# A change to a kernel

A Trainium2 kernel in raw Bass. Each change is traced through the code before it is run; then its result is given, and at the end why.

## The inputs

From the reference program:

~~~python
kernel_name = 'mk_hybrid_d1_jaxref_r4_d95e26'
~~~

The reference program's inputs, by name, type and shape:

~~~text
L0_attn_a_x: float32 [4, 1024, 256]
L0_attn_a_W1: float32 [256, 768]
L0_attn_a_b1: float32 [768]
L0_attn_a_Wp: float32 [256, 256]
L0_attn_a_bp: float32 [256]
L0_attn_b_Wq: float32 [256, 256]
L0_attn_b_Wk: float32 [256, 256]
L0_attn_b_Wv: float32 [256, 256]
L0_attn_b_Wo: float32 [256, 256]
L0_attn_b_last_k_init: float32 [63, 16, 16]
L0_attn_b_last_v_init: float32 [63, 16, 16]
L0_ffn_w_gate: int32 [768, 256]
L0_ffn_w_up: int32 [768, 256]
L0_ffn_w_down: int32 [256, 768]
~~~

## The kernel

This version passes the check below. Parts that the changes do not touch are left out, as marked.

~~~python
from contextlib import ExitStack
import numpy as np
import concourse.bass as bass
from concourse import mybir
P = 128
B, S, E = 4, 1024, 256
HEADS, DH = 16, 16
GROUPS, HG = 4, 4
W = 64
HIDDEN = 768
NT = S // P
HALF = S // 2
KPAD = W + S + W
SP_ROWS = 6 * DH
# ... lines 15 to 17 left out
M_HID = HIDDEN // P
EPS = 1e-5
QSCALE = 0.25
DEQUANT = float(np.float32(1.0 / 127.0))
MASKED = -1.0e30
RING = 3
V_FIRST = 4
# ... lines 25 to 31 left out
class Plan:
    def __init__(self, causal):
        self.causal = causal
        self.vt = NT if causal else NT + 1
        self.n_j = NT if causal else NT + 1
# ... lines 37 to 39 left out
        self.b_units = [u for j in range(self.n_j) for u in self.units(j, self.b_width(j))]
        self.n_a, self.n_b = len(self.a_units), len(self.b_units)
        self.b_upto = [1 + max(n for n, u in enumerate(self.b_units) if u[0] == j) for j in range(self.n_j)]
        ahead = [0.9 + 0.05 * n for n in range(20)]
        _, self.events = min((self.order(lead) for lead in ahead), key=lambda x: x[0])
        self.ring = [e for e in self.events if e[0] in "QATB"]
        kinds = ["MD" if e[0] in "MD" else e[0] for e in self.events]
        self.nth = {e: kinds[:n].count(kinds[n]) for n, e in enumerate(self.events)}
        self.slot = {e: (n + 2) % RING for n, e in enumerate(self.ring)}
        self.before = {e: self.ring[n - RING] if n >= RING else None for n, e in enumerate(self.ring)}
    def units(self, tile, width):
        per = 4 if width <= 256 else 2 if width <= 512 else 1
# ... lines 52 to 60 left out
    def order(self, lead):
        events = []
# ... lines 63 to 124 left out
        after = 2 if self.causal else 0
# ... lines 126 to 131 left out
        fill = [("P", 0, t) for t in range(V_FIRST, self.vt)]
        fill = [("Q", 1, 0)] + fill[:2] + [("Q", 1, 1)] + fill[2:]
        while a_next < GROUPS * self.n_a or b_next < GROUPS * self.n_b:
# ... lines 135 to 162 left out
            else:
# ... lines 164 to 176 left out
                if kb + 1 in self.b_upto:
# ... lines 178 to 192 stand in the diff
    img_qkv = [nc.dram_tensor(f"img_qkv{a}", [P, 3072], F32, kind="Internal").ap() for a in range(2)]
    img_wp = [nc.dram_tensor(f"img_wp{a}", [P, 1024], F32, kind="Internal").ap() for a in range(2)]
    img_gu = nc.dram_tensor("img_gu", [P, 6144], F32, kind="Internal").ap()
    ones_dram = nc.dram_tensor("ones_dram", [2, HEADS * KPAD], BF16, kind="Internal").ap()
    with ExitStack() as ctx:
# ... lines 198 to 208 left out
        def sem(name):
            return ctx.enter_context(nc.semaphore(name))
        ring = ctx.enter_context(nc.psum_tensor("ring", [P, RING, 2, 512], F32))
        opsum = ctx.enter_context(nc.psum_tensor("opsum", [P, 2, 512], F32))
        X = sb("X", [P, NT, E], F32)
# ... lines 214 to 217 left out
        rest = at("rest", r_xt + 18432 + 4096, [P, 4, HALF], F32)
        wp_sb = at("wp_sb", r_xt + 18432, [P, 2, 512], F32R)
        o_hi = at("o_hi", r_xt + 18432 + 8192, [P, 2, HALF], F32R)
# ... lines 221 to 224 left out
        h_hi = at("h_hi", r_z + 24576, [P, M_HID, S], F32R)
        h_lo = at("h_lo", r_z + 49152, [P, M_HID, S], F32R)
# ... lines 227 to 229 left out
        probs = at("probs", r_p, [P, 2, HG, S], F32)
        q_part = at("q_part", r_p, [P, 2, 3, S], BF16)
        k_part = at("k_part", r_p + 12288, [P, 2, 3, KPAD], BF16)
        gate = at("gate", r_p, [P, 2, HALF], F32)
        hid = at("hid", r_p + 4096, [P, 2, HALF], F32)
# ... lines 235 to 247 left out
        onf = at("onf", r_o + 4096, [P, 2, HALF], F32)
        x_next = at("x_next", r_o, [P, NT, E], F32)
        ident = sb("ident", [P, P], F32)
        ident_b = sb("ident_b", [P, P], BF16)
        mask_a = [sb("mask_a0", [P, P], BF16), sb("mask_a1", [P, P + W], BF16)]
# ... lines 253 to 255 left out
        bias_p = sb("bias_p", [P, E], F32)
        bias_qk = sb("bias_qk", [P, 4], F32)
        bias_q4 = sb("bias_q4", [P, 4], F32)
        v_pre = sb("v_pre", [W, E], F32)
        k_pre = sb("k_pre", [P, 2, 3, W], BF16)
# ... lines 261 to 266 left out
        table = sb("table", [P, 9], F32)
# ... lines 268 to 282 left out
        s_wide = sem("second_part_of_gate_and_up")
        s_wide_dn = sem("second_part_of_down")
        s_dve = sem("dve_setup")
        s_ones = sem("ones_stored")
# ... lines 287 to 293 stand in the diff
                  "v_ready v_done masked direct a_ready a_max t_ready peak_hi peak_done peak_rows "
                  "b_ready exp_done pv_done o_copied sums_out0 sums_out1 rsum_done rsum_back0 rsum_back1 "
# ... lines 296 to 298 left out
        (x_in, qkv_in, wp_in, gu_in, ones_in, kpads, stats_done, aggr_done, std_done, rstd_done, xn_done,
# ... lines 300 to 303 left out
         gu_ready, gate_done, hid_done, h_hi_done, h_lo_done, table_in) = names.values()
        stack_in = (stack0, stack1, stack2)
# ... lines 306 to 334 stand in the diff
        def split_at(n):
# ... lines 336 to 346 left out
        def part_of(n):
            heads, h, which = n // 4, n // 2 % 2, n % 2
            if which == 0:
                return q_part[:, heads, :, HALF * h:HALF * h + HALF]
            return k_part[:, heads, :, cols(h)]
        def proj_bank(t):
            return (ring[:, 2, 0, :], ring[:, 2, 1, :], opsum[:, 0, :])[t % 3]
        def normed(g):
            return osb if g == GROUPS - 1 else onf
# ... lines 356 to 358 left out
        def _(pool):
# ... lines 360 to 377 left out
            pool.memset(table[:], 0.0).then_inc(s_pool, 1)
            for t in (xt_hi, xt_lo):
                for c in (0, W + S):
# ... lines 381 to 440 stand in the diff
                if 2 * base + h:
                    dve.wait_ge(turned, 2 * base + h)
                for t in range(4 * h, 4 * h + 4):
                    dve.tensor_scalar(xn[:, t % 4, :], src[:, t, :], mv[:, t, 0:1], rstd[:, t:t + 1],
                                      ALU.subtract, ALU.mult).then_inc(xn_done, 1)
            def second_part(h, base):
                dve.wait_ge(xhi_done, 2 * base + h + 1)
                dve.tensor_tensor(xt_lo[:, :, cols(h)], ring[:, h, :, :], xt_hi[:, :, cols(h)].bitcast(F32),
                                  ALU.subtract).then_inc(xlo_done, 1)
            def residual(n, t, psum):
                dve.wait_ge(proj_ready, NT * n + t + 1)
                dve.tensor_tensor(X[:, t, :], X[:, t, :], psum[:, 0:E], ALU.add).then_inc(res_done, 1)
            def parts(a, n):
# ... lines 454 to 459 left out
                dve.wait_ge(part_rest, 8 * a + n + 1)
                dve.tensor_copy(part[:, 1, :], rest[:, n % 4, :]).then_inc(part_mid, 1)
            def attention(a):
                plan = PLANS[a]
# ... lines 464 to 471 stand in the diff
                        i, h, heads, _ = unit = plan.a_units[k]
                        dve.wait_ge(a_ready, A_BASE[a] + g * plan.n_a + k + 1)
# ... lines 474 to 495 left out
                    elif kind == "D":
                        dve.wait_ge(pv_done, V_BASE[a] + plan.n_j * g + plan.last[k] + 1)
                        dve.wait_ge(on_f, NORMED * a + plan.nth["M", g - 1, k] + 1)
                        dve.stream_shuffle(osb[:, k, :], opsum[:, k, :], [1] * 32).then_inc(bcast_done, 1)
                        dve.wait_ge(bcast_done, NORMED * a + plan.nth[e] + 1)
                        dve.reciprocal(osb[:, k, :], osb[:, k, :]).then_inc(direct, 1)
# ... lines 502 to 518 stand in the diff
                    dve.wait_ge(gate_done, 12 * a + k + 1)
                    if k >= 2:
                        dve.wait_ge(h_lo_done, 12 * a + k - 1)
                    dve.scalar_tensor_tensor(out=hid[:, k % 2, :], in0=ring[:, GU_SLOT[k], 1, :],
# ... lines 523 to 556 stand in the diff
                for t in range(NT):
                    dve.bn_stats(stats[:, t, :], x_next[:, t, :]).then_inc(stats_done, 1)
                    dve.wait_ge(stats_done, t + 1)
                    dve.bn_aggr(mv[:, t, :], stats[:, t, :]).then_inc(aggr_done, 1)
            stats_first()
            for n, (_, _, ints) in enumerate(weights):
# ... lines 563 to 567 left out
                src, hi, lo = split_at(n)
                dve.wait_ge(s_first, n + 1)
                if n >= 2:
                    dve.wait_ge(s_img[n % 2], stored_before(n))
# ... lines 572 to 583 stand in the diff
            dve.wait_ge(s_wide_dn, 1)
            dve.tensor_reduce(second[:, 0:1], opsum[:, 0, 0:2 * P], AX.X, ALU.max).then_inc(s_wide, 1)
# ... lines 586 to 609 left out
            dve.tensor_tensor(bias_p[:], bias_p[:], ring[:, 2, 0, 0:E], ALU.add).then_inc(s_bias, 1)
            dve.wait_ge(s_bias, 3)
            for i in range(2):
# ... lines 613 to 624 stand in the diff
                act.wait_ge(s_raw[n], 16)
# ... lines 626 to 630 left out
            def root(h, base):
                act.wait_ge(aggr_done, NT * base + 4 * h + 4)
                act.activation(std[:, 4 * h:4 * h + 4], mv[:, 4 * h:4 * h + 4, 1], ACT.Sqrt,
                               bias=EPS).then_inc(std_done, 1)
            def first_of_turned(h, base):
# ... lines 636 to 646 stand in the diff
                               opsum[rows, t % 2, 0:E].rearrange("p (h d) -> p h d", d=DH),
                               ACT.Copy).then_inc(v_done, 1)
            def attention(a):
                plan = PLANS[a]
                for e in plan.events:
# ... lines 652 to 654 left out
                    elif kind == "Q":
                        for which in range(2):
                            n = 8 * a + 4 * g + 2 * k + which
                            m = 2 * g + which
                            act.wait_ge(qk_ready, n + 1)
                            if n >= 2:
# ... lines 661 to 673 stand in the diff
                        jt, h, heads, _ = unit = plan.b_units[k]
                        j = g * plan.n_j + jt
# ... lines 676 to 682 left out
                        act.activation(probs[:, j % 2, h:h + heads, 0:w], heads_of(plan.slot[e], unit, w),
                                       ACT.Exp).then_inc(exp_done, 1)
                    elif kind == "C":
# ... lines 686 to 695 stand in the diff
                        act.wait_ge(on_f, NORMED * a + plan.nth[mult] + 1)
                        if 4 * a + g:
# ... lines 698 to 706 stand in the diff
                def first_part(k):
                    n, m = divmod(k, M_HID)
                    act.wait_ge(hid_done, 12 * a + k + 1)
                    act.activation(h_hi[:, m, HALF * n:HALF * n + HALF], hid[:, k % 2, :],
# ... lines 711 to 717 stand in the diff
                    act.activation(gate[:, k % 2, :], ring[:, GU_SLOT[k], 0, :], ACT.Silu,
                                   scale=DEQUANT).then_inc(gate_done, 1)
# ... lines 720 to 743 stand in the diff
                for tt in range(4):
                    pe.wait_ge(xn_done, NT * base + 4 * h + tt + 1)
                    for k in range(2):
                        last = pe.transpose(ring[:, h, k, P * tt:P * tt + P], xn[:, tt, P * k:P * k + P],
                                            ident[:])
# ... lines 749 to 756 stand in the diff
                    for k in range(2):
                        hi = w_qkv[:, 512 * k + P * m:512 * k + P * m + P]
                        lo = w_qkv[:, 1024 + 512 * k + P * m:1024 + 512 * k + P * m + P]
                        pe.matmul(dst, hi, xt_hi[:, k, cols(n)], start=(k == 0), stop=False)
                        pe.matmul(dst, hi, xt_lo[:, k, cols(n)], start=False, stop=False)
# ... lines 762 to 768 stand in the diff
                for k in range(2):
                    wv = w_qkv[:, 2048 + 512 * k:2048 + 512 * k + 512]
                    pe.matmul(dst, xt_hi[:, k, c:c + P], wv[:, 0:E], start=(k == 0), stop=False)
                    pe.matmul(dst, xt_hi[:, k, c:c + P], wv[:, E:2 * E], start=False, stop=False)
                    last = pe.matmul(dst, xt_lo[:, k, c:c + P], wv[:, 0:E], start=False, stop=(k == 1))
                last.then_inc(v_ready, 1)
            def project(a, t):
# ... lines 776 to 782 left out
                for k in range(2):
                    hi, lo = on_hi[:, k, P * t:P * t + P], on_lo[:, k, P * t:P * t + P]
                    pe.matmul(dst, hi, wp_sb[:, k, 0:E], start=(k == 0), stop=False)
                    pe.matmul(dst, hi, wp_sb[:, k, E:2 * E], start=False, stop=False)
                    last = pe.matmul(dst, lo, wp_sb[:, k, 0:E], start=False, stop=(k == 1))
# ... lines 788 to 795 stand in the diff
                    if plan.before[e]:
# ... lines 797 to 802 left out
                def masks(slot, unit, width, mask):
                    _, _, heads, per = unit
                    w = mask.shape[-1]
                    together = 2 if per == 256 else 1
                    for n in range(0, heads, together):
                        dst = flat(slot)[:, per * n:per * (n + together)]
                        dst = dst.rearrange("p (h c) -> p h c", h=together)[:, :, width - w:width]
                        last = pe.matmul(dst, ident_b[:], mask[:, None, :].to_broadcast([P, together, w]),
                                         start=False, stop=True, skip_group_check=True)
                    return last
                for e in plan.events:
                    kind, g, k = e
# ... lines 815 to 826 stand in the diff
                            pe.wait_ge(stack_in[0], 192 * (a + 1))
                        if g == 0 and i == 4 and h0 == 0:
                            pe.wait_ge(stack_in[1], 192 * (a + 1))
                        if g == 2 and k == 0:
# ... lines 831 to 837 stand in the diff
                                d = min(512, w - c)
# ... lines 839 to 845 stand in the diff
                        pe.transpose(ring[0:32, plan.slot[e], 0, 0:P], peak[:, g % 2, :],
                                     ident[:]).then_inc(t_ready, 1)
                    elif kind == "B":
                        if k == 0:
                            pe.wait_ge(peak_rows, 32 * (4 * a + g + 1))
                            if g == 0:
                                pe.wait_ge(ones_in, 16 * (a + 1))
                        slot_free(e)
# ... lines 854 to 876 stand in the diff
                            pe.wait_ge(v_done, VT_BASE[a] + a + VT[a])
                        q0, q1 = plan.queries(k)
                        for bank in range(2):
                            c0, c1 = max(q0, 512 * bank), min(q1, 512 * bank + 512)
                            if c0 >= c1:
# ... lines 882 to 890 left out
                        last.then_inc(pv_done, 1)
                    elif kind == "O":
                        project(a, k)
# ... lines 894 to 912 stand in the diff
                        for kk in range(2):
                            hi, lo = w_gu_sb[:, 0, kk, f:f + P], w_gu_sb[:, 1, kk, f:f + P]
# ... lines 915 to 920 left out
                def down(t):
# ... lines 922 to 931 left out
                    last.then_inc(proj_ready, 1)
                pe.wait_ge(gu_in, 32 * (a + 1))
# ... lines 934 to 950 stand in the diff
            pe.wait_ge(s_split, 2)
            for k in range(4 * HIDDEN // P):
                lo = st_lo[0][:, P * k:P * k + P]
# ... lines 954 to 962 left out
            for k in range(2 * M_HID):
                lo = w_dn_sb[:, k // 2, E + P * (k % 2):E + P * (k % 2) + P]
                last = pe.matmul(opsum[:, 0, P:2 * P], lo, lo, start=(k == 0), stop=(k == 2 * M_HID - 1))
            last.then_inc(s_wide_dn, 1)
# ... lines 967 to 982 stand in the diff
            out_rows = out.rearrange("b (t p) e -> b p t e", p=P)
            def load(n):
                src, _, ints = weights[n]
# ... lines 986 to 1022 left out
            def load_qkv(a):
                sp.dma_start(w_qkv[:].bitcast(F32), img_qkv[a]).then_inc(qkv_in, 16)
# ... lines 1025 to 1027 left out
            load_qkv(0)
            for n in (4, 5):
# ... lines 1030 to 1057 stand in the diff
                    lo, hi = (0, S) if half is None else (HALF * half, HALF * half + HALF)
                    at_heads = slice(8 * heads, 8 * heads + 8)
                    for blk in range(6):
                        if (Q_PART, K_PART)[which][blk] != part:
                            continue
                        rows = slice(blk, SP_ROWS, 6)
# ... lines 1064 to 1077 stand in the diff
                        sp.wait_ge(peak_done, 4 * a + g + 1)
                        for r in range(2):
# ... lines 1080 to 1089 left out
                    elif kind == "K":
                        sp.wait_ge(on_lo_done, NORMED * a + plan.nth["H", g, k] + 1)
                        rows = slice(64 * (g % 2), 64 * (g % 2) + 64)
                        c = slice(HALF * k, HALF * k + HALF)
                        for dst, src in ((on_hi, o_hi), (on_lo, normed(g))):
                            sp.dma_start(dst[rows, g // 2, c].bitcast(F32),
# ... lines 1096 to 1127 stand in the diff
    import concourse.bacc as bacc
    from concourse.bass_utils import run_bass_kernel_spmd
# ... lines 1130 to 1138 left out
        return rows(np.concatenate([qk, np.asarray(v)], axis=1))
# ... lines 1140 to 1171 left out
~~~

## The check

Each version is built for the chip and then run in the instruction-level simulator with its race detector on. The run must end, and the outputs must be finite and agree with the reference within bounds. A version can fail by a data race, a semaphore race, a deadlock, NaN or inf, wrong values, a read of memory that it has not written, or a refusal by the build. The simulator fills memory that was never written with NaN and refuses most reads of bytes that still belong to an earlier tile.

## Change 1, to the kernel above

~~~diff
--- before.py
+++ after.py
@@ -178,15 +178,16 @@
                     later.append((act + (1.2 if self.causal else 0.1), ("V", gb, j)))
         flush(float("inf"))
         return max(pe, dve, act), events
-PLANS = (Plan(True), Plan(False))
-A_BASE = (0, GROUPS * PLANS[0].n_a)
-B_BASE = (0, GROUPS * PLANS[0].n_b)
-V_BASE = (0, GROUPS * PLANS[0].n_j)
-A_ALL = A_BASE[1] + GROUPS * PLANS[1].n_a
-B_ALL = B_BASE[1] + GROUPS * PLANS[1].n_b
-V_ALL = V_BASE[1] + GROUPS * PLANS[1].n_j
-VT = (NT, NT + 1)
-VT_BASE = (0, NT)
+PLANS = (Plan(True), Plan(False)) * B
+def running(counts):
+    return [sum(counts[:n]) for n in range(len(counts) + 1)]
+A_BASE = running([GROUPS * p.n_a for p in PLANS])
+B_BASE = running([GROUPS * p.n_b for p in PLANS])
+V_BASE = running([GROUPS * p.n_j for p in PLANS])
+MASKED_BASE = running([GROUPS * p.n_j if p.causal else 0 for p in PLANS])
+VT = (NT, NT + 1) * B
+VT_BASE = running(VT)
+LAYERS = 2 * B
 COPIED, NORMED = 2 * GROUPS - 2, 2 * GROUPS
 GU_SLOT = (0, 2, 0, 2, 1, 0, 2, 1, 0, 2, 1, 0)
 def layers_kernel(nc, x, att_a, att_b, b_qk, b_v, wp_a, wp_b, b_p, w_gu, w_dn, k_init, v_init, out):
@@ -287,7 +288,6 @@
         arrived = sem("engines_arrived")
         go_on = {n: sem(f"go_on_{n}") for n in ("pool", "dve", "act", "pe")}
         out_stored = sem("out_stored")
-        x_free = sem("x_free")
         names = {}
         for n in ("x_in qkv_in wp_in gu_in ones_in kpads stats_done aggr_done std_done rstd_done xn_done "
                   "turned xhi_done xlo_done qk_ready qk_evac part_hi part_rest part_mid part_lo stack0 stack1 stack2 "
@@ -306,29 +306,11 @@
         sums_out = (sums_out0, sums_out1)
         rsum_back = (rsum_back0, rsum_back1)
         packed = (packed0, packed1)
-        totals = {
-            x_in: 16, qkv_in: 32, wp_in: 32, gu_in: 64, ones_in: 32, kpads: 2,
-            stats_done: 4 * NT, aggr_done: 4 * NT, std_done: 8, rstd_done: 8, xn_done: 4 * NT,
-            turned: 8, xhi_done: 8, xlo_done: 8,
-            qk_ready: 16, qk_evac: 16, part_hi: 16, part_rest: 16, part_mid: 16, part_lo: 16,
-            stack0: 2 * 192, stack1: 2 * 192, stack2: 2 * 192, v_ready: sum(VT), v_done: sum(VT) + 1,
-            masked: V_BASE[1], direct: 4,
-            a_ready: A_ALL, a_max: A_ALL, t_ready: 8, peak_hi: 8, peak_done: 8, peak_rows: 8 * 32,
-            b_ready: B_ALL, exp_done: B_ALL, pv_done: V_ALL,
-            o_copied: 12, sums_out0: 96, sums_out1: 96, rsum_done: 12, rsum_back0: 96, rsum_back1: 96,
-            bcast_done: 16, on_f: 16, on_hi_done: 16, on_lo_done: 16, packed0: 256, packed1: 256, x_bias: 2,
-            proj_ready: 4 * NT, res_done: 4 * NT,
-            gu_ready: 24, gate_done: 24, hid_done: 24, h_hi_done: 24, h_lo_done: 24, table_in: 8,
-        }
-        assert set(totals) == set(names.values())
-        first = {x_in: 16, qkv_in: 16, stats_done: NT, aggr_done: NT, std_done: 2, rstd_done: 2, xn_done: NT,
-                 turned: 2, xhi_done: 2, xlo_done: 2}
-        counted = range(min(s.num for s in totals), max(s.num for s in totals) + 1)
-        assert len(counted) == len(totals)
         weights = [(w_gu, 2 * 2 * HIDDEN, True), (att_a, 2 * 768, False), (att_b, 2 * 768, False),
                    (w_dn, M_HID * 256, True), (wp_a, 2 * 256, False), (wp_b, 2 * 256, False)]
         block = ctx.enter_context(nc.Block())
-        def end_batch(eng, go):
+        next_x = range(1, LAYERS - 1, 2)
+        def set_up(eng, go):
             eng.sem_inc(arrived, 1)
             eng.wait_ge(go, 1)
             eng.sem_clear(go)
@@ -381,60 +363,58 @@
                     pool.memset(t[:, :, c:c + W].bitcast(F32), 0.0).then_inc(s_pool, 1)
             pool.memset(V[:], 1.0).then_inc(s_pool, 1)
             pool.wait_ge(s_dve, 1)
-            end_batch(pool, go_on["pool"])
-            def k_pads():
-                pool.wait_ge(pv_done, V_BASE[1])
-                pool.tensor_copy(k_part[:, :, :, 0:W], k_pre[:]).then_inc(kpads, 1)
-                pool.memset(k_part[:, :, :, W + S:], 0.0).then_inc(kpads, 1)
-            with pool.Fori(0, B):
-                for a in range(2):
-                    for n in range(8):
-                        pool.wait_ge(part_mid, 8 * a + n + 1)
-                        part = part_of(n)
-                        pool.tensor_tensor(part[:, 2, :], rest[:, n % 4, :], part[:, 1, :],
-                                           ALU.subtract).then_inc(part_lo, 1)
-                    if a == 0:
-                        pool.wait_ge(x_free, 1)
-                        pool.tensor_tensor(X[:], x_next[:], bias_p[:, None, :].to_broadcast([P, NT, E]),
-                                           ALU.add).then_inc(x_bias, 1)
-                        pool.sem_clear(x_free)
-                        pool.wait_ge(x_bias, 1)
-                        pool.memset(onf[:], 0.0).then_inc(x_bias, 1)
-                    plan = PLANS[a]
-                    for e in plan.events:
-                        kind, g, k = e
-                        if kind == "H":
-                            pool.wait_ge(on_hi_done, NORMED * a + plan.nth[e] + 1)
-                            o = normed(g)[:, k, :]
-                            pool.tensor_tensor(o.bitcast(F32R), o, o_hi[:, k, :].bitcast(F32),
-                                               ALU.subtract).then_inc(on_lo_done, 1)
-                        elif a == 0 and kind == "B" and k + 1 in plan.b_upto:
-                            j = plan.b_units[k][0]
-                            pool.wait_ge(exp_done, g * plan.n_b + k + 1)
-                            block = probs[:, (g * plan.n_j + j) % 2, :, 0:P]
-                            pool.affine_select(out=block, in_=block, compare_op=ALU.is_ge, fill=0.0, base=0,
-                                               pattern=[[0, HG], [1, P]],
-                                               channel_multiplier=-1).then_inc(masked, 1)
-                    if a == 0:
-                        k_pads()
-                    for k in range(12):
-                        n, m = divmod(k, M_HID)
-                        pool.wait_ge(h_hi_done, 12 * a + k + 1)
-                        c = slice(HALF * n, HALF * n + HALF)
-                        pool.tensor_tensor(h_lo[:, m, c], hid[:, k % 2, :], h_hi[:, m, c].bitcast(F32),
-                                           ALU.subtract).then_inc(h_lo_done, 1)
-                end_batch(pool, go_on["pool"])
+            set_up(pool, go_on["pool"])
+            for a in range(LAYERS):
+                causal = a % 2 == 0
+                for n in range(8):
+                    pool.wait_ge(part_mid, 8 * a + n + 1)
+                    part = part_of(n)
+                    pool.tensor_tensor(part[:, 2, :], rest[:, n % 4, :], part[:, 1, :],
+                                       ALU.subtract).then_inc(part_lo, 1)
+                if causal:
+                    pool.wait_ge(x_in, 8 * a + 16)
+                    pool.wait_ge(out_stored, 16 * a)
+                    pool.tensor_tensor(X[:], x_next[:], bias_p[:, None, :].to_broadcast([P, NT, E]),
+                                       ALU.add).then_inc(x_bias, 1)
+                    pool.wait_ge(x_bias, a + 1)
+                    pool.memset(onf[:], 0.0).then_inc(x_bias, 1)
+                plan = PLANS[a]
+                for e in plan.events:
+                    kind, g, k = e
+                    if kind == "H":
+                        pool.wait_ge(on_hi_done, NORMED * a + plan.nth[e] + 1)
+                        o = normed(g)[:, k, :]
+                        pool.tensor_tensor(o.bitcast(F32R), o, o_hi[:, k, :].bitcast(F32),
+                                           ALU.subtract).then_inc(on_lo_done, 1)
+                    elif causal and kind == "B" and k + 1 in plan.b_upto:
+                        j = plan.b_units[k][0]
+                        pool.wait_ge(exp_done, B_BASE[a] + g * plan.n_b + k + 1)
+                        block = probs[:, (g * plan.n_j + j) % 2, :, 0:P]
+                        pool.affine_select(out=block, in_=block, compare_op=ALU.is_ge, fill=0.0, base=0,
+                                           pattern=[[0, HG], [1, P]],
+                                           channel_multiplier=-1).then_inc(masked, 1)
+                if causal:
+                    pool.wait_ge(pv_done, V_BASE[a + 1])
+                    pool.tensor_copy(k_part[:, :, :, 0:W], k_pre[:]).then_inc(kpads, 1)
+                    pool.memset(k_part[:, :, :, W + S:], 0.0).then_inc(kpads, 1)
+                for k in range(12):
+                    n, m = divmod(k, M_HID)
+                    pool.wait_ge(h_hi_done, 12 * a + k + 1)
+                    c = slice(HALF * n, HALF * n + HALF)
+                    pool.tensor_tensor(h_lo[:, m, c], hid[:, k % 2, :], h_hi[:, m, c].bitcast(F32),
+                                       ALU.subtract).then_inc(h_lo_done, 1)
         @block.vector
         def _(dve):
             def stats_of(n, t):
-                src = x_next if n == 3 else X
-                if n < 3:
+                src = x_next if n % 4 == 3 else X
+                if n % 4 < 3:
                     dve.wait_ge(res_done, NT * n + t + 1)
                 dve.bn_stats(stats[:, t, :], src[:, t, :]).then_inc(stats_done, 1)
-                dve.wait_ge(stats_done, NT * (n % 4) + t + 1)
+                dve.wait_ge(stats_done, NT * (n + 1) + t + 1)
                 dve.bn_aggr(mv[:, t, :], stats[:, t, :]).then_inc(aggr_done, 1)
-            def scale(n, h, base):
-                src = x_next if n == 3 else X
+            def scale(n, h):
+                src = x_next if n % 4 == 3 else X
+                base = n + 1
                 dve.wait_ge(std_done, 2 * base + h + 1)
                 dve.reciprocal(rstd[:, 4 * h:4 * h + 4], std[:, 4 * h:4 * h + 4]).then_inc(rstd_done, 1)
                 dve.wait_ge(rstd_done, 2 * base + h + 1)
@@ -464,8 +444,8 @@
                 for e in plan.events:
                     kind, g, k = e
                     if kind == "Q":
-                        if a == 1 and (g, k) == (0, 1):
-                            second_part(1, 1)
+                        if not plan.causal and (g, k) == (0, 1):
+                            second_part(1, 2 * a)
                         for which in range(2):
                             parts(a, 4 * g + 2 * k + which)
                     elif kind == "A":
@@ -502,17 +482,17 @@
                         dve.wait_ge(direct, 2 * a + k + 1)
                         dve.tensor_tensor(osb[:, k, :], opsum[:, k, :], osb[:, k, :], ALU.mult).then_inc(on_f, 1)
                     elif kind == "O":
-                        if a == 0 and k == 0:
-                            dve.wait_ge(x_bias, 1)
+                        if plan.causal and k == 0:
+                            dve.wait_ge(x_bias, a + 1)
                         residual(2 * a, k, proj_bank(k))
                         stats_of(2 * a, k)
-                scale(2 * a, 0, 2 * a)
+                scale(2 * a, 0)
                 for t in range(4, NT):
                     residual(2 * a, t, proj_bank(t))
                     stats_of(2 * a, t)
                     if t == 5:
-                        second_part(0, 2 * a)
-                scale(2 * a, 1, 2 * a)
+                        second_part(0, 2 * a + 1)
+                scale(2 * a, 1)
             def ffn(a):
                 n = 2 * a + 1
                 for k in range(12):
@@ -523,34 +503,38 @@
                                              scalar=DEQUANT * DEQUANT, in1=gate[:, k % 2, :],
                                              op0=ALU.mult, op1=ALU.mult).then_inc(hid_done, 1)
                     if k == 1:
-                        second_part(1, 2 * a)
+                        second_part(1, 2 * a + 1)
                     if k >= 9:
                         residual(n, k - 9, opsum[:, (k - 9) % 2, :])
-                        if a == 0:
+                        if a % 2 == 0:
                             stats_of(n, k - 9)
-                    if a == 1 and k >= 8:
+                    if a in next_x and k >= 8:
                         if k == 8:
-                            dve.wait_ge(x_in, 16)
+                            dve.wait_ge(x_in, 8 * a + 24)
                         stats_of(n, 2 * (k - 8))
                         stats_of(n, 2 * (k - 8) + 1)
                 residual(n, 3, opsum[:, 1, :])
-                if a == 0:
+                if a % 2 == 0:
                     stats_of(n, 3)
-                scale(n, 0, n)
-                residual(n, 4, opsum[:, 0, :])
-                if a == 0:
+                    scale(n, 0)
+                    residual(n, 4, opsum[:, 0, :])
                     stats_of(n, 4)
-                    second_part(0, n)
+                    second_part(0, n + 1)
                     for t in range(5, NT):
                         residual(n, t, opsum[:, t % 2, :])
                         stats_of(n, t)
-                    scale(n, 1, n)
+                    scale(n, 1)
+                elif a in next_x:
+                    scale(n, 0)
+                    residual(n, 4, opsum[:, 0, :])
+                    second_part(0, n + 1)
+                    scale(n, 1)
+                    residual(n, 5, opsum[:, 1, :])
+                    second_part(1, n + 1)
+                    for t in range(6, NT):
+                        residual(n, t, opsum[:, t % 2, :])
                 else:
-                    second_part(0, n)
-                    scale(n, 1, n)
-                    residual(n, 5, opsum[:, 1, :])
-                    second_part(1, n)
-                    for t in range(6, NT):
+                    for t in range(4, NT):
                         residual(n, t, opsum[:, t % 2, :])
             def stats_first():
                 dve.wait_ge(x_in, 16)
@@ -572,12 +556,12 @@
                     dve.wait_ge(s_wide, 1)
                 dve.tensor_tensor(lo, src, hi.bitcast(F32), ALU.subtract).then_inc(s_split, 1)
                 if n == 0:
-                    scale(3, 0, 0)
+                    scale(-1, 0)
                     dve.wait_ge(s_small, 16 * 6)
                     dve.tensor_copy(bv_all[:], bv_col[:, :, None].to_broadcast([P, 2, P])).then_inc(s_bias, 1)
                 elif n == 1:
                     second_part(0, 0)
-                    scale(3, 1, 0)
+                    scale(-1, 1)
                 elif n == 2:
                     second_part(1, 0)
             dve.wait_ge(s_wide, 1)
@@ -613,12 +597,10 @@
                 dve.wait_ge(s_img[i], 64 * (3, 2)[i])
             dve.wait_ge(s_ones, 32)
             dve.engine_nop().then_inc(s_dve, 1)
-            end_batch(dve, go_on["dve"])
-            with dve.Fori(0, B):
-                for a in range(2):
-                    attention(a)
-                    ffn(a)
-                end_batch(dve, go_on["dve"])
+            set_up(dve, go_on["dve"])
+            for a in range(LAYERS):
+                attention(a)
+                ffn(a)
         @block.scalar
         def _(act):
             def first_of_weights(n):
@@ -636,11 +618,11 @@
                 act.wait_ge(turned, 2 * base + h + 1)
                 act.activation(xt_hi[:, :, cols(h)], ring[:, h, :, :], ACT.Copy).then_inc(xhi_done, 1)
             def load_table(function, n):
-                act.activation(table[:, n:n + 1], table[:, 8:9], function).then_inc(table_in, 1)
+                act.activation(table[:, n % 8:n % 8 + 1], table[:, 8:9], function).then_inc(table_in, 1)
             def value(a, t):
                 act.wait_ge(v_ready, VT_BASE[a] + t + 1)
-                rows = slice(W if a == 1 and t == 0 else 0, P)
-                if a == 1 and t == 0:
+                rows = slice(W if a % 2 and t == 0 else 0, P)
+                if a % 2 and t == 0:
                     act.activation(V[0:W, 0, :, :, 0], v_pre[:].rearrange("p (h d) -> p h d", d=DH),
                                    ACT.Copy).then_inc(v_done, 1)
                 act.activation(V[rows, t, :, :, 0],
@@ -661,13 +643,13 @@
                                 act.wait_ge(part_rest, n - 1)
                                 act.wait_ge(part_hi, n - 1)
                             act.activation(t32[:, n % 2, :], ring[:, plan.slot[e], which, :], ACT.Identity,
-                                           bias=bias_q4[:, m:m + 1] if a == 0 else 0.0,
+                                           bias=bias_q4[:, m:m + 1] if plan.causal else 0.0,
                                            scale=(QSCALE, 1.0)[which]).then_inc(qk_evac, 1)
                             act.wait_ge(qk_evac, n + 1)
                             act.activation(part_of(n - 8 * a)[:, 0, :], t32[:, n % 2, :],
                                            ACT.Copy).then_inc(part_hi, 1)
-                        if a == 1 and (g, k) == (0, 0):
-                            first_of_turned(1, 1)
+                        if not plan.causal and (g, k) == (0, 0):
+                            first_of_turned(1, 2 * a)
                         if (g, k) == (1, 1):
                             load_table(ACT.Exp, 4 * a)
                     elif kind == "B":
@@ -686,10 +668,10 @@
                         act.wait_ge(pv_done, V_BASE[a] + plan.n_j * g + plan.last[k] + 1)
                         if g:
                             act.wait_ge(on_f, NORMED * a + plan.nth["M", g - 1, k] + 1)
-                        elif a == 0:
-                            act.wait_ge(x_bias, 2)
+                        elif plan.causal:
+                            act.wait_ge(x_bias, a + 2)
                         else:
-                            act.wait_ge(packed[k], 128)
+                            act.wait_ge(packed[k], 128 * a)
                         act.activation(osb[:, k, :], opsum[:, k, :], ACT.Copy).then_inc(o_copied, 1)
                     elif kind == "H":
                         mult = ("D" if g == GROUPS - 1 else "M", g, k)
@@ -698,9 +680,9 @@
                             act.wait_ge(packed[k], 32 * (4 * a + g))
                         act.activation(o_hi[:, k, :], normed(g)[:, k, :], ACT.Copy).then_inc(on_hi_done, 1)
                 load_table(ACT.Sqrt, 4 * a + 1)
-                root(0, 2 * a)
-                first_of_turned(0, 2 * a)
-                root(1, 2 * a)
+                root(0, 2 * a + 1)
+                first_of_turned(0, 2 * a + 1)
+                root(1, 2 * a + 1)
                 load_table(ACT.Silu, 4 * a + 2)
             def ffn(a):
                 n = 2 * a + 1
@@ -711,7 +693,7 @@
                                    ACT.Copy).then_inc(h_hi_done, 1)
                 for k in range(12):
                     if k == 2:
-                        first_of_turned(1, 2 * a)
+                        first_of_turned(1, 2 * a + 1)
                     act.wait_ge(gu_ready, 12 * a + k + 1)
                     if k >= 2:
                         act.wait_ge(hid_done, 12 * a + k - 1)
@@ -720,24 +702,23 @@
                     if k:
                         first_part(k - 1)
                 first_part(11)
-                load_table(ACT.Sqrt, 4 * a + 3)
-                root(0, n)
-                first_of_turned(0, n)
-                root(1, n)
-                if a == 1:
-                    first_of_turned(1, n)
+                if a % 2 == 0 or a in next_x:
+                    load_table(ACT.Sqrt, 4 * a + 3)
+                    root(0, n + 1)
+                    first_of_turned(0, n + 1)
+                    root(1, n + 1)
+                if a in next_x:
+                    first_of_turned(1, n + 1)
             root(0, 0)
             root(1, 0)
             for n in range(len(weights)):
                 first_of_weights(n)
                 if n in (0, 1):
                     first_of_turned(n, 0)
-            end_batch(act, go_on["act"])
-            with act.Fori(0, B):
-                for a in range(2):
-                    attention(a)
-                    ffn(a)
-                end_batch(act, go_on["act"])
+            set_up(act, go_on["act"])
+            for a in range(LAYERS):
+                attention(a)
+                ffn(a)
         @block.tensor
         def _(pe):
             def turn(h, base):
@@ -749,8 +730,7 @@
                 last.then_inc(turned, 1)
             def qk(a, e):
                 _, p, n = e
-                if a == 1:
-                    pe.wait_ge(xlo_done, 2 + n + 1)
+                pe.wait_ge(xlo_done, 4 * a + n + 1)
                 for which in range(2):
                     m = 2 * p + which
                     dst = ring[:, PLANS[a].slot[e], which, :]
@@ -762,7 +742,9 @@
                         last = pe.matmul(dst, lo, xt_hi[:, k, cols(n)], start=False, stop=(k == 1))
                     last.then_inc(qk_ready, 1)
             def value(a, t):
-                c = P * t + (W if a == 0 else 0)
+                c = P * t + (0 if a % 2 else W)
+                if t == 0:
+                    pe.wait_ge(res_done, 2 * NT * a)
                 if t >= 2:
                     pe.wait_ge(v_done, VT_BASE[a] + a + t - 1)
                 dst = opsum[:, t % 2, 0:E]
@@ -788,8 +770,7 @@
                 last.then_inc(proj_ready, 1)
             def attention(a):
                 plan = PLANS[a]
-                if a == 1:
-                    pe.wait_ge(qkv_in, 16)
+                pe.wait_ge(qkv_in, 16 * (a + 1))
                 released = {"A": (a_max, A_BASE[a], plan.n_a), "B": (exp_done, B_BASE[a], plan.n_b),
                             "T": (peak_done, 4 * a, 1)}
                 def slot_free(e):
@@ -815,12 +796,12 @@
                     if kind == "P":
                         value(a, k)
                     elif kind == "Q":
-                        if a == 1 and (g, k) == (0, 0):
-                            pe.wait_ge(hid_done, 10)
+                        if a and (g, k) == (0, 0):
+                            pe.wait_ge(hid_done, 12 * a - 2)
                         slot_free(e)
                         qk(a, e)
-                        if a == 1 and (g, k) == (0, 0):
-                            turn(1, 1)
+                        if not plan.causal and (g, k) == (0, 0):
+                            turn(1, 2 * a)
                     elif kind == "A":
                         i, h0, heads, per = unit = plan.a_units[k]
                         if g == 0 and k == 0:
@@ -831,7 +812,7 @@
                             pe.wait_ge(stack_in[2], 192 * (a + 1))
                         slot_free(e)
                         w = plan.a_width(i)
-                        first_key = W if a == 0 else P * i
+                        first_key = W if plan.causal else P * i
                         for n in range(heads):
                             q = q_st[0:SP_ROWS, HG * g + h0 + n, P * i:P * i + P]
                             for c in range(0, w, 512):
@@ -839,7 +820,7 @@
                                 pe.matmul(flat(plan.slot[e])[:, per * n + c:per * n + c + d], q,
                                           k_st[0:SP_ROWS, HG * g + h0 + n, first_key + c:first_key + c + d],
                                           start=(per * n % 512 == 0), stop=False, skip_group_check=True)
-                        masks(plan.slot[e], unit, w, mask_a[a][:]).then_inc(a_ready, 1)
+                        masks(plan.slot[e], unit, w, mask_a[a % 2][:]).then_inc(a_ready, 1)
                     elif kind == "T":
                         slot_free(e)
                         pe.wait_ge(a_max, A_BASE[a] + plan.n_a * (g + 1))
@@ -854,23 +835,23 @@
                         j, h0, heads, per = unit = plan.b_units[k]
                         q0, q1 = plan.queries(j)
                         w = q1 - q0
-                        first_key = P * j + (W if a == 0 else 0)
+                        first_key = P * j + (W if plan.causal else 0)
                         for n in range(heads):
                             kk = k_st[:, HG * g + h0 + n, first_key:first_key + P]
                             for c in range(0, w, 512):
                                 d = min(512, w - c)
                                 last = pe.matmul(flat(plan.slot[e])[:, per * n + c:per * n + c + d], kk,
                                                  q_st[:, HG * g + h0 + n, q0 + c:q0 + c + d],
-                                                 start=(per * n % 512 == 0), stop=(a == 0),
+                                                 start=(per * n % 512 == 0), stop=plan.causal,
                                                  skip_group_check=True)
-                        if a == 1:
+                        if not plan.causal:
                             first = q0 - (P * j - W)
                             last = masks(plan.slot[e], unit, w, mask_b[:, first:first + w])
                         last.then_inc(b_ready, 1)
                     elif kind == "V":
                         jj = g * plan.n_j + k
-                        if a == 0:
-                            pe.wait_ge(masked, jj + 1)
+                        if plan.causal:
+                            pe.wait_ge(masked, MASKED_BASE[a] + jj + 1)
                         else:
                             pe.wait_ge(exp_done, B_BASE[a] + g * plan.n_b + plan.b_upto[k])
                         if k == 0 and g == 0:
@@ -894,19 +875,19 @@
                 for t in range(4, NT):
                     project(a, t)
                     if t == 5:
-                        turn(0, 2 * a)
+                        turn(0, 2 * a + 1)
             def ffn(a, wide_weights):
                 n = 2 * a + 1
                 def gate_up(k):
                     h, m = divmod(k, M_HID)
-                    pe.wait_ge(xlo_done, 4 * a + h + 1)
+                    pe.wait_ge(xlo_done, 4 * a + h + 3)
                     before = [n for n in range(k) if GU_SLOT[n] == GU_SLOT[k]]
                     if before:
                         pe.wait_ge(hid_done, 12 * a + before[-1] + 1)
                     elif GU_SLOT[k] == 2:
                         pe.wait_ge(res_done, 2 * NT * a + NT)
                     elif GU_SLOT[k] == 1:
-                        pe.wait_ge(xlo_done, 4 * a + 2)
+                        pe.wait_ge(xlo_done, 4 * a + 4)
                     for u in range(2):
                         dst = ring[:, GU_SLOT[k], u, :]
                         f = HIDDEN * u + P * m
@@ -934,17 +915,17 @@
                 for k in range(12):
                     gate_up(k)
                     if k == 1:
-                        turn(1, 2 * a)
+                        turn(1, 2 * a + 1)
                     if k >= 9:
                         down(k - 9)
                 down(3)
                 for t in range(4, NT):
                     down(t)
-                    if t == 4:
+                    if t == 4 and (a % 2 == 0 or a in next_x):
                         pe.wait_ge(hid_done, 12 * a + 12)
-                        turn(0, n)
-                    if t == 5 and a == 1:
-                        turn(1, n)
+                        turn(0, n + 1)
+                    if t == 5 and a in next_x:
+                        turn(1, n + 1)
             pe.wait_ge(s_pool, 3)
             for h in range(2):
                 turn(h, 0)
@@ -967,16 +948,14 @@
             pe.wait_ge(s_wide, 2)
             pe.transpose(opsum[0:1, 1, 0:P], second[:, 0:1], ident[:]).then_inc(s_wide, 1)
             pe.wait_ge(s_wide, 5)
-            end_batch(pe, go_on["pe"])
+            set_up(pe, go_on["pe"])
             has_second = pe.value_load(wide[0:1, 0:1], min_val=0, max_val=1)
-            with pe.Fori(0, B):
-                for a in range(2):
-                    attention(a)
-                    with pe.If(has_second > 0):
-                        ffn(a, True)
-                    with pe.Else():
-                        ffn(a, False)
-                end_batch(pe, go_on["pe"])
+            for a in range(LAYERS):
+                attention(a)
+                with pe.If(has_second > 0):
+                    ffn(a, True)
+                with pe.Else():
+                    ffn(a, False)
         @block.sync
         def _(sp):
             x_rows = x.rearrange("b (t p) e -> b p t e", p=P)
@@ -1030,28 +1009,18 @@
                 store(n)
             sp.wait_ge(s_ones, 32)
             sp.wait_ge(s_dve, 1)
-            late = (stats_done, aggr_done, std_done, rstd_done, xn_done, turned, xhi_done, xlo_done,
-                    proj_ready, res_done)
-            def next_batch(reached):
-                for s, n in reached.items():
-                    sp.wait_ge(s, n)
-                sp.wait_ge(arrived, 4)
-                sp.sem_clear(counted)
-                sp.sem_clear(arrived)
-                for go in go_on.values():
-                    sp.sem_inc(go, 1)
             def load_gu(a, part, groups):
                 sp.wait_ge(b_ready, B_BASE[a] + groups * PLANS[a].n_b)
                 sp.dma_start(w_gu_sb[:, part, :, :].rearrange("p k c -> p (k c)").bitcast(F32),
                              img_gu[:, 3072 * part:3072 * part + 3072]).then_inc(gu_in, 16)
             def attention(a):
                 plan = PLANS[a]
-                if a == 1:
-                    sp.wait_ge(proj_ready, 2 * NT)
+                if a:
+                    sp.wait_ge(proj_ready, 2 * NT * a)
                 sp.dma_start(k_st[SP_ROWS:MAX_ROWS, :, :].rearrange("p h c -> p (h c)"),
                              ones_dram).then_inc(ones_in, 16)
-                if a == 1:
-                    sp.wait_ge(kpads, 2)
+                if not plan.causal:
+                    sp.wait_ge(kpads, a + 1)
                 def stack(which, heads, half, part):
                     n = 8 * a + 4 * heads + 2 * (1 if half is None else half) + which
                     sp.wait_ge((part_hi, part_mid, part_lo)[part], n + 1)
@@ -1064,14 +1033,14 @@
                         if which == 0:
                             dst, src = q_st[rows, at_heads, lo:hi], q_part[:, heads, part, lo:hi]
                         else:
-                            c = slice(W + lo - (W if a == 1 and lo == 0 else 0),
-                                      W + hi + (W if a == 1 and hi == S else 0))
+                            c = slice(W + lo - (W if a % 2 and lo == 0 else 0),
+                                      W + hi + (W if a % 2 and hi == S else 0))
                             dst, src = k_st[rows, at_heads, c], k_part[:, heads, part, c]
                         sp.dma_start(dst, src).then_inc(stack_in[2 if heads else half], 16)
                 for heads, half in ((0, 0), (0, 1), (1, None)):
                     for which, part in ((0, 0), (0, 1), (1, 0), (0, 2), (1, 1), (1, 2)):
                         stack(which, heads, half, part)
-                sp.dma_start(wp_sb[:].rearrange("p g c -> p (g c)").bitcast(F32), img_wp[a]).then_inc(wp_in, 16)
+                sp.dma_start(wp_sb[:].rearrange("p g c -> p (g c)").bitcast(F32), img_wp[a % 2]).then_inc(wp_in, 16)
                 for e in plan.events:
                     kind, g, k = e
                     if kind == "T":
@@ -1096,32 +1065,29 @@
                                          src[0:P:2, k, :].bitcast(F32)).then_inc(packed[k], 16)
                     elif e == ("B", 2, 1):
                         load_gu(a, 0, 2)
-                    elif e == ("B", 3, 1) and a == 0:
+                    elif e == ("B", 3, 1) and plan.causal:
                         load_gu(a, 1, 3)
-                if a == 1:
+                if not plan.causal:
                     load_gu(a, 1, 3)
-            next_batch(first)
-            sp.sem_inc(out_stored, 32)
-            with sp.Fori(0, B) as b:
-                sp.wait_ge(out_stored, 32)
-                sp.sem_clear(out_stored)
-                sp.sem_inc(x_free, 1)
-                for a in range(2):
-                    attention(a)
-                    if a == 1:
-                        for k in range(2):
-                            sp.wait_ge(packed[k], 256)
-                        sp.dma_start(x_next[:], x_rows[(b + 1) % B]).then_inc(x_in, 16)
+            sp.wait_ge(arrived, 4)
+            for go in go_on.values():
+                sp.sem_inc(go, 1)
+            for a in range(LAYERS):
+                b = a // 2
+                attention(a)
+                if a in next_x:
+                    for k in range(2):
+                        sp.wait_ge(packed[k], 128 * (a + 1))
+                    sp.dma_start(x_next[:], x_rows[b + 1]).then_inc(x_in, 16)
+                if a < LAYERS - 1:
                     sp.wait_ge(proj_ready, 2 * NT * a + NT)
-                    load_qkv(1 - a)
-                for s, n in totals.items():
-                    if s not in late:
-                        sp.wait_ge(s, n)
-                sp.wait_ge(res_done, 3 * NT + 4)
-                sp.dma_start(out_rows[b, :, 0:4], X[:, 0:4, :]).then_inc(out_stored, 16)
-                next_batch({s: totals[s] for s in late})
-                sp.dma_start(out_rows[b, :, 4:NT], X[:, 4:NT, :]).then_inc(out_stored, 16)
-            sp.wait_ge(out_stored, 32)
+                    load_qkv((a + 1) % 2)
+                if a % 2:
+                    for h in range(2):
+                        sp.wait_ge(res_done, 2 * NT * a + NT + 4 * h + 4)
+                        sp.dma_start(out_rows[b, :, 4 * h:4 * h + 4],
+                                     X[:, 4 * h:4 * h + 4, :]).then_inc(out_stored, 16)
+            sp.wait_ge(out_stored, 32 * B)
 def kernel(L0_attn_a_x, L0_attn_a_W1, L0_attn_a_b1, L0_attn_a_Wp, L0_attn_a_bp, L0_attn_b_Wq, L0_attn_b_Wk,
            L0_attn_b_Wv, L0_attn_b_Wo, L0_attn_b_last_k_init, L0_attn_b_last_v_init, L0_ffn_w_gate, L0_ffn_w_up,
            L0_ffn_w_down):
~~~

### Trace

1. Hunks in order.
 - Plans: `PLANS`, `VT` and the base tables become eight-entry lists or running sums; `LAYERS = 8`. `x_free`, `totals`, `first`, `counted` and the per-batch clears go; `set_up` remains.
 - Pool: `Fori` becomes `range(LAYERS)`, with waits on `x_in`, `out_stored`, `x_bias`, `exp_done` and `pv_done` at absolute counts.
 - Vector: `stats_of`, `scale` and `second_part` take base n + 1, and the last layer loses its next-x work.
 - Scalar: table column `n % 8`; parity tests replace `a == 1`; packed and x_bias counts become absolute.
 - Tensor: new waits on xlo_done, res_done, qkv_in and hid_done, masks by parity, `MASKED_BASE`, and eight If/Else pairs.
 - Sync: barriers and clears leave; `next_x` loads, `load_qkv((a + 1) % 2)` and stores use absolute counts.

2. With the clears gone, every semaphore grows over all eight layers. Each wait must therefore equal the increments of all earlier layers plus the local count. The numbering of turned x comes first. `scale(-1, h)` gives base 0, attention of layer a gives 2a+1, its FFN 2a+2. `qk` waits `xlo_done, 4 * a + n + 1`, which is 2·(2a)+n+1 and matches base 2a. `gate_up` waits `4 * a + h + 3`, which is 2·(2a+1)+h+1. For a = 1, FFN n = 3 calls `second_part(0, 4)` and `second_part(1, 4)`, so layer 2 finds xlo_done at 10, which is 4·2+2. For a = 7 nothing is turned by PE, ACT or DVE, because 7 is not in `range(1, 7, 2)`. The three engines agree.

3. Do x loads and stores line up? x_in is 16 at first, then 32, 48 and 64 after layers 1, 3 and 5. DVE waits `8 * a + 24`: 32, 48, 64. Pool waits `8 * a + 16` for a = 0, 2, 4, 6: 16, 32, 48, 64. out_stored gains 32 per batch, and Pool at a = 2 waits 32 before it overwrites `X`. x_bias gains 2 per even layer; Pool waits a+1 and ACT a+2, so layer 2 needs 3 and 4, and gets them. These counts close.

4. Packed, kpads and masked. Each layer gives packed[k] four groups times two DMAs times 16, or 128. `packed[k], 128 * a` and `128 * (a + 1)` fit. kpads gains two per even layer; layer 3 waits 4 and has 4. `MASKED_BASE` adds only causal layers, and only those increment `masked`. qkv_in is 16 from set-up and gains 16 per layer, so `16 * (a + 1)` fits.

5. PSUM reuse. Slot 2 of the ring was last used by FFN k = 9, and `hid_done, 12 * a - 2` at layer a means ten FFN blocks of layer a-1 are read. opsum is guarded at t = 0 by `pe.wait_ge(res_done, 2 * NT * a)`; for a = 2 that is 32, all residuals of two layers. DVE reaches 32 without needing layer 2's values, so there is no cycle here.

6. The V counts remain. Who increments v_done? ACT's `value(a, t)` gives one per t, and for `a % 2 and t == 0` one more from the `v_pre` copy. Layers therefore add 8, 10, 8, 10 and so on. The removed totals said `v_done: sum(VT) + 1` for two layers, in agreement. `VT_BASE = running(VT)` is 0, 8, 17, 25, 34, ... The true count on entry to layer a is VT_BASE[a] + a // 2: 0, 8, 18, 26, 36.

7. The waits still add `a`, not the number of odd layers. In `value`: `pe.wait_ge(v_done, VT_BASE[a] + a + t - 1)`. For a = 0 and t = 2 it waits 1, correct. For a = 1 and t = 2 it waits 8+1+1 = 10; the pad copy gives 9 and value 0 gives 10, correct. For a = 2 and t = 2 it waits 17+2+1 = 20; entry is 18 and values 0 and 1 give 20. That is one stricter than needed but can be met. For t = 7 it waits 25, which is 18 plus values 0 to 6, again reachable.

8. Next, the wait before the first PV matmuls: `if k == 0 and g == 0:` then `pe.wait_ge(v_done, VT_BASE[a] + a + VT[a])`, which the diff leaves alone. Layer 0: 0+0+8 = 8, reached. Layer 1: 8+1+9 = 18, reached as 8+10. Layer 2: 17+2+8 = 27. The count available is 18 on entry plus 8 values with no pad copy, which is 26. Could anything else raise it? The next v_done increment belongs to layer 3's ACT `value`, or its pad copy, behind `act.wait_ge(v_ready, VT_BASE[3] + 1)` and behind ACT's whole layer 2. That needs PE to get past this wait. ACT's layer 2 itself needs `pv_done` for its C events. So PE stands on 27 with 26 for ever.

9. Even were this wait passed, layer 4 at t = 2 asks 34+4+1 = 39 against 36+2 = 38, another unmeetable wait. The old loop reset the counters after two layers, so `a` was 0 or 1 and equalled the extra copies needed.

10. Other places, briefly. `table[:, n % 8:n % 8 + 1]` rewrites a column two layers later on the same ACT engine, with long semaphore chains between. It is weaker than the PE stall. Left-out lines with counts such as rsum cannot be judged; they do not alter the v_done arithmetic.

11. Weighing: the v_done wait in layer 2 is short by one on every schedule, and nothing printed shows an earlier certain fault. The forecast is that PE stops before the first PV of layer 2, ACT, DVE, Pool and SP stop behind it, and the run never ends.

Verdict before the run: it deadlocks (chance of passing: 3 in 100).

### Result

The version deadlocked.

~~~text
DeadlockException: Deadlock detected!
simulate(): machine quiescent with 61 timeline(s) still parked — deadlock:
  core 0 I-10705: parked on SemWait { wait: SyncWait { sync_type: semaphore, id: 147, ant_name: Some("v_done"), wait_mode: sem_ge_imm, wait_value: Some(27), wait_reg: None }, receive_overhead_ns: 29 }
  core 0 I-1901: parked on SemWait { wait: SyncWait { sync_type: semaphore, id: 150, ant_name: Some("a_ready"), wait_mode: sem_ge_imm, wait_value: Some(159), wait_reg: None }, receive_overhead_ns: 7 }
[cut]
~~~

## Trying a fix

Steps 6 to 8 found this fault: the message parks a wait on `v_done` at 27, step 8's count for layer 2, where 26 is the most available. Both printed `v_done` waits should add `(a + 1) // 2`, the `v_pre` copies made so far, instead of `a`.

~~~diff
--- before.py
+++ after.py
@@ -747,5 +747,5 @@
                     pe.wait_ge(res_done, 2 * NT * a)
                 if t >= 2:
-                    pe.wait_ge(v_done, VT_BASE[a] + a + t - 1)
+                    pe.wait_ge(v_done, VT_BASE[a] + (a + 1) // 2 + t - 1)
                 dst = opsum[:, t % 2, 0:E]
                 for k in range(2):
@@ -856,5 +856,5 @@
                             pe.wait_ge(exp_done, B_BASE[a] + g * plan.n_b + plan.b_upto[k])
                         if k == 0 and g == 0:
-                            pe.wait_ge(v_done, VT_BASE[a] + a + VT[a])
+                            pe.wait_ge(v_done, VT_BASE[a] + (a + 1) // 2 + VT[a])
                         q0, q1 = plan.queries(k)
                         for bank in range(2):
~~~

The final `v_done` waits become 8, 18, 26, 36, 44, 54, 62 and 72, exactly what `value` has given by the end of each layer. The waits inside `value` still cover the bank's earlier reader. Layers 2 to 7 now run for the first time, so a left-out count still built for two layers, or a reuse once ordered by the removed barrier, could show. The printed counts agree, which favours a pass. Chance of passing: 84 in 100.

The patched version passed the check.

The run confirms the two `v_done` counts together; neither hunk ran alone, and the patched version was not run on a chip. The patch cures the fault: the waits follow the copies that ACT makes, and the change's aim is kept. The forecast's "Layers 2 to 7 now run for the first time" is too wide: PE had already entered layer 2 when it parked. No further printed place shows the slip.

## Why change 1 failed

A wait for a count can be met only if the increments issued up to that point, without its help, reach it. `VT_BASE` counts values but not the `v_pre` copies, so the added term has to be the odd layers up to and including a. Before the change, `a` was only 0 or 1 and each batch cleared the counters, so `a` was that number.

A chip would hang too. By the code's arithmetic no increment can come, and the Trainium skill's page on debugging hangs names unsatisfiable semaphore waits as a cause.

The trace in hindsight. Step 8 decided the case, and its arithmetic holds. Step 2 is false in "For a = 7 nothing is turned by PE, ACT or DVE": layer 7 still turns half 1 of base 14 (`turn(1, 2 * a)`) and both halves of base 15; only the next x is skipped.

Step 9's second fault, 39 against 38, is real by arithmetic but was never reached in the run. The patched version asks 34 + 2 + 1 = 37 there. Step 10 left the unprinted rsum lines unjudged; the pass shows that the remaining counts meet the check.

To carry over. When a loop that clears its semaphores is unrolled into absolute counts, recompute every surviving wait that uses the loop index as a stand-in for a number of increments, at every index that the old loop never took. Include waits the diff does not touch.
